# A change to a kernel

A Trainium2 kernel in raw Bass for eight cores. Each change is traced through the code before it is run; then its result is given, and at the end why.

## The inputs

From the reference program:

~~~python
kernel_name = 'mk_prb_d1_jaxref_1024_b3e958'
def setup_inputs(seed: int = 0):
    np.random.seed(seed)
    _w = jnp.asarray
    def _L0_attn_setup():
        import jax, jax.numpy as jnp
        import numpy as np
        EMBED_DIM = 1024
        NUM_HEADS = 16
        HEAD_DIM = EMBED_DIM // NUM_HEADS
        key = jax.random.key(seed)
        k1, k2, k3 = jax.random.split(key, 3)
        B, S, E = (2, 2048, EMBED_DIM)
        x = jax.random.normal(k1, (B, S, E), dtype=jnp.float32)
        w_qkv = jax.random.normal(k2, (3 * E, E), dtype=jnp.float32) * (1.0 / np.sqrt(E))
        w_out = jax.random.normal(k3, (E, E), dtype=jnp.float32) * (1.0 / np.sqrt(E))
        return {'x': x, 'w_qkv': w_qkv, 'w_out': w_out}
    _L0_attn_in = _L0_attn_setup()
    def _L0_ffn_setup():
        import jax, jax.numpy as jnp
        import numpy as np
        B, S, D, H, E, K = (4, 2048, 1024, 4096, 4, 2)
        key = jax.random.key(seed)
        ks = jax.random.split(key, 7)
        s1 = 1.0 / np.sqrt(D)
        s2 = 1.0 / np.sqrt(H)
        return {'x': jax.random.normal(ks[0], (B, S, D), jnp.float32), 'w1': jax.random.uniform(ks[1], (E, D, H), jnp.float32, -s1, s1), 'b1': jax.random.uniform(ks[2], (E, H), jnp.float32, -s1, s1), 'w2': jax.random.uniform(ks[3], (E, H, D), jnp.float32, -s2, s2), 'b2': jax.random.uniform(ks[4], (E, D), jnp.float32, -s2, s2), 'wr': jax.random.uniform(ks[5], (D, E), jnp.float32, -s1, s1), 'br': jax.random.uniform(ks[6], (E,), jnp.float32, -s1, s1)}
    _L0_ffn_in = _L0_ffn_setup()
    _d = {
        "L0_attn_x": _L0_attn_in["x"],
        "L0_attn_w_qkv": _L0_attn_in["w_qkv"],
        "L0_attn_w_out": _L0_attn_in["w_out"],
        "L0_ffn_w1": _L0_ffn_in["w1"],
        "L0_ffn_b1": _L0_ffn_in["b1"],
        "L0_ffn_w2": _L0_ffn_in["w2"],
        "L0_ffn_b2": _L0_ffn_in["b2"],
        "L0_ffn_wr": _L0_ffn_in["wr"],
        "L0_ffn_br": _L0_ffn_in["br"],
    }
    _x0 = _d["L0_attn_x"]
    _d["L0_attn_x"] = jax.random.normal(jax.random.fold_in(jax.random.key(seed), 1), (8, 2048, 1024), dtype=_x0.dtype)
    del _x0
    return _d
~~~

## The kernel

This version passes the check below. Parts that the changes do not touch are left out, as marked.

~~~python
import contextlib
import numpy as np
import concourse.bass as bass
import concourse.mybir as mybir
from concourse.bass_utils import run_bass_kernel_spmd
F32 = mybir.dt.float32
BF16 = mybir.dt.bfloat16
I32 = mybir.dt.int32
AF = mybir.ActivationFunctionType
ALU = mybir.AluOpType
AX = mybir.AxisListType
S = 2048
D = 1024
NE = 4
# ... lines 15 to 22 left out
class _Plan:
# ... lines 24 to 26 left out
    def brk(self, cond=None):
        self.blocks.append({e: [] for e in ENGINES})
        if cond is not None:
            self.conds[len(self.blocks) - 1] = cond
    def emit(self, eng, fn):
        self.blocks[-1][eng].append(fn)
# ... lines 33 to 44 left out
    def run(self, nc):
        for k, blk_ops in enumerate(self.blocks):
# ... lines 47 to 49 left out
            def body(e, ops):
                if cond is None:
# ... lines 52 to 57 left out
            with nc.Block() as blk:
                for eng, add in (("sync", blk.sync), ("gpsimd", blk.gpsimd), ("tensor", blk.tensor),
                                 ("vector", blk.vector), ("scalar", blk.scalar)):
                    ops = blk_ops[eng]
                    if ops:
                        add(lambda e, ops=ops: body(e, ops))
def build_nc():
# ... lines 65 to 69 left out
    w1_h = nc.dram_tensor("w1", [NE, D, HID], F32, kind="ExternalInput")
    b1_h = nc.dram_tensor("b1", [NE, HID], F32, kind="ExternalInput")
    w2_h = nc.dram_tensor("w2", [NE, HID, D], F32, kind="ExternalInput")
    b2_h = nc.dram_tensor("b2", [NE, D], F32, kind="ExternalInput")
    wr_h = nc.dram_tensor("wrt", [NE, D], F32, kind="ExternalInput")
    br_h = nc.dram_tensor("br", [NE], F32, kind="ExternalInput")
# ... lines 76 to 78 left out
    def at(name, shape, dt, off):
        return nc.alloc_sbuf_tensor_at(name, shape, dt, offset=base + off)
    top = [0]
    def small(name, shape, dt=F32):
# ... lines 83 to 85 left out
        t = at(name, shape, dt, top[0])
# ... lines 87 to 111 left out
    b1st = at("b1st", [32, 512], F32, top[0])
# ... lines 113 to 121 left out
    iot_i = at("iot_i", [128, 128], I32, top[0])
# ... lines 123 to 146 left out
    SMALL = 14080
    assert top[0] <= SMALL, top[0]
    o_xn, o_v, o_g, o_qk = SMALL, SMALL + 32768, SMALL + 65536, SMALL + 81920
    o_p = o_qk + 16384
    o_cat = o_p + 24576
    o_wv = o_cat + 32768
    o_wp = o_wv + 16384
    o_xg = o_wp + 8192
    xn_fm = at("xn_fm", [128, NDC * S], BF16, o_xn)
    v_sb = at("v_sb", [128, NTS * NPAIR * 192], BF16, o_v)
    q_sb = [at(f"q{i}", [128, S], BF16, o_qk + 8192 * i) for i in range(2)]
    k_sb = [at(f"k{i}", [128, S], BF16, o_qk + 4096 + 8192 * i) for i in range(2)]
    p_sb = [at(f"p{i}", [128, 1024], BF16, o_p + 2048 * i) for i in range(3)]
    rcp = at("rcp", [128, 512], F32, o_p + 6144)
    usb = [at(f"usb{i}", [128, 1024], F32, o) for i, o in enumerate((o_wv, o_p + 16384, o_qk, o_qk + 12288))]
    coefT = at("coefT", [128, S], BF16, o_p + 20480)
    cat = at("cat", [128, NPAIR * S], BF16, o_cat)
    wv = [at(f"wv{i}", [128, 4096], BF16, o_wv + 8192 * i) for i in range(2)]
    wo = at("wo_sb", [128, 8192], BF16, o_wv)
    wp = [at(f"wp{i}", [128, 2048], BF16, o_wp + 4096 * i) for i in range(2)]
    wr_bc = at("wr_bc", [128, 4096], F32, o_xg)
# ... lines 168 to 174 stand in the diff
          enumerate((o_wp, o_wp + 4096, o_p + 16384))]
    w1b = [at(f"w1b{i}", [128, 4096], BF16, o_xn + 8192 * i) for i in range(4)]
    h_sb = at("h_sb", [128, 16 * PITCH], BF16, o_v)
    gacc = at("gacc", [128, 1024], F32, o_v + 36864)
    c8 = at("c8", [8, 1024], F32, o_p + 16384)
    cst = at("cst", [128, 1024], BF16, o_wp + 6144)
    dst4 = [at(f"dst{i}", [128, 1024], F32, o_cat + 36864 + 4096 * i) for i in range(4)]
    gw = at("gw", [128, 4096], BF16, o_v + 40960)
    w2b = [at(f"w2b{i}", [128, 4096], BF16, o_qk + 8192 * i) for i in range(4)]
    yacc = at("yacc", [128, 9 * 1024], F32, o_cat)
    xg = at("xg", [128, 8 * PITCH], BF16, o_xg)
    xstA = [at(f"xstA{i}", [128, 1024], BF16, o_p + 8192 + 2048 * i) for i in range(4)]
    xstB = [at(f"xstB{i}", [128, 1024], BF16, o_cat + 36864 + 2048 * i) for i in range(9)]
    assert o_xg + 18432 <= nc.sbuf_top - base, (o_xg + 18432, nc.sbuf_top - base)
    def xtile(ts):
        return xt[ts - ts % 2][:, (ts % 2) * 1024:(ts % 2 + 1) * 1024]
    P01 = nc.alloc_psum_tensor("P01", [128, 1024], F32)
    P23 = nc.alloc_psum_tensor("P23", [128, 1024], F32)
# ... lines 193 to 197 left out
    names = ["SX", "SWR", "SWO", "SWRB", "SB2", "ST", "SV", "SS", "SG", "SXT", "SGW"]
    for pre, n in (("SXD", 8), ("SWV", 2), ("SWQ", 2), ("SXR", 3), ("SY", 3), ("SA", 2),
                   ("SGA", 9), ("SWA", 4), ("SWB", 4), ("SCD", 4), ("SAH", 4), ("SAL", 2), ("SXN", 4)):
        names += [f"{pre}{i}" for i in range(n)]
    sem = {n: ctx.enter_context(nc.semaphore(n)) for n in names}
    C = {n: 0 for n in sem}
    P = _Plan()
    def W(eng, s, v):
        if v > 0:
            P.emit(eng, lambda e, s=s, v=v: e.wait_ge(sem[s], v))
    def I(eng, s, fn, n=1):
        if n >= 16 and C[s] > 0:
            W(eng, s, C[s])
        C[s] += n
        v = C[s]
        P.emit(eng, lambda e, fn=fn, s=s, n=n: fn(e).then_inc(sem[s], n))
        return v
# ... lines 215 to 249 left out
    def _consts2(g):
# ... lines 251 to 260 left out
        for e_ in range(NE):
# ... lines 262 to 276 left out
    def bias_columns():
        W("tensor", "SX", v_b1)
        v_t = 0
        for e_ in range(NE):
# ... lines 281 to 294 left out
    def group(key, pre, mms, evict):
        def gen():
# ... lines 297 to 301 left out
            for i, fn in enumerate(mms):
                f = lambda t, fn=fn: fn(t, FB[b])
                if i + 1 < len(mms):
                    E("tensor", f)
                else:
                    guard[b] = evict(FB[b], I("tensor", "ST", f))
                    done.add(key)
                yield
        return gen()
    def qk_group(hp, tt, isq, eng="vector"):
# ... lines 312 to 316 left out
        mms = [lambda t, bank, dc=dc: t.matmul(
# ... lines 318 to 320 left out
        def evict(bank, v):
            W("vector", "ST", v)
            if hp == 1 and tt == 0:
                W("vector", *u_read[0])
# ... lines 325 to 327 left out
        return group(("q" if isq else "k", hp, tt), pre, mms, evict)
    def v_group(half, ts, on_act):
        def pre():
            return [(f"SWV{half}", 16), xn_ev[ts]]
        mms = [lambda t, bank, dc=dc: t.matmul(
            bank, xn_fm[:, dc * S + ts * 128:dc * S + (ts + 1) * 128],
            wv[half][:, dc * 512:(dc + 1) * 512],
            start=(dc == 0), stop=(dc == NDC - 1)) for dc in range(NDC)]
        def evict(bank, v):
            dst = bass.AP(v_sb, (ts * NPAIR + half * 4) * 192,
                          [[NTS * NPAIR * 192, 128], [192, 4], [128, 2], [1, 64]])
            src = bank.rearrange("p (g h c) -> p g h c", g=4, h=2)
            if on_act:
                W("scalar", "ST", v)
                r = ("SS", I("scalar", "SS", lambda s: s.activation(dst, src, AF.Identity)))
            else:
                W("vector", "ST", v)
                r = ("SV", I("vector", "SV", lambda d: d.tensor_copy(dst, src)))
            v_ev[(half, ts)] = r
            return r
        return group(("v", half, ts), pre, mms, evict)
    def run_all(g):
# ... lines 350 to 356 stand in the diff
        if half == 0:
            E("vector", lambda v: v.drain())
        E("vector", lambda v: v.scalar_tensor_tensor(
            junk[:, half * 512:(half + 1) * 512], xtile(ts)[:, half * 512:(half + 1) * 512], mv[:, 2 * ts:2 * ts + 1],
# ... lines 361 to 367 stand in the diff
            for h in range(2):
                E("vector", lambda v, ts=ts, h=h: v.bn_stats(
                    bst[:, (ts % 4) * 12 + h * 6:(ts % 4) * 12 + h * 6 + 6],
                    xtile(ts)[:, h * 512:(h + 1) * 512]))
        E("vector", lambda v: v.drain())
        v_mv = 0
        for ts in (2 * j, 2 * j + 1):
            v_mv = I("vector", "SV", lambda v, ts=ts: v.bn_aggr(
                mv[:, 2 * ts:2 * ts + 2],
                bst[:, (ts % 4) * 12:(ts % 4) * 12 + 12].rearrange("p (h c) -> p h c", c=6)))
        sl = slice(2 * j, 2 * j + 2)
        E("vector", lambda v: v.drain())
        v_ng = I("vector", "SV", lambda v: v.tensor_scalar_mul(nmr_a[:, sl], mv3[:, sl, 0], -1.0))
        W("scalar", "SV", v_mv)
        E("scalar", lambda s: s.activation(std_a[:, sl], mv3[:, sl, 1], AF.Ln, bias=ceps[:, 0:1]))
        E("scalar", lambda s: s.drain())
        E("scalar", lambda s: s.activation(r_a[:, sl], std_a[:, sl], AF.Exp, scale=cm05[:, 0:1]))
        W("scalar", "SV", v_ng)
        E("scalar", lambda s: s.drain())
        v_n = 0
        for ts in (2 * j, 2 * j + 1):
# ... lines 389 to 391 left out
    def norm_rows(ts, v_nm):
        W("scalar", "SS", v_nm)
        if ts >= 4:
            W("scalar", "ST", v_tr[ts - 4])
            W("scalar", f"SXN{ts % 4}", C[f"SXN{ts % 4}"])
        v_xn[ts] = I("scalar", "SS", lambda s: s.activation(
            xnb[ts % 4][:], xtile(ts), AF.Identity, bias=nmr_a[:, ts:ts + 1], scale=r_a[:, ts:ts + 1]))
        W("gpsimd", "SS", v_xn[ts])
        I("gpsimd", f"SXN{ts % 4}", lambda e: e.dma_start(
            xn_h.ap()[ts * 128:(ts + 1) * 128, :], xnb[ts % 4][:]), 16)
    def transpose_in(ts):
        tb = SB[ts % 2]
        W("tensor", "SS", v_xn[ts])
        W("tensor", *trg[ts % 2])
        for dc in range(NDC):
            fn = (lambda t, dc=dc: t.matmul(
                tb[:, dc * 128:(dc + 1) * 128], xnb[ts % 4][:, dc * 128:(dc + 1) * 128],
                identb[:], start=True, stop=True))
            if dc < NDC - 1:
                E("tensor", fn)
            else:
                v_tr[ts] = I("tensor", "ST", fn)
    def transpose_out(ts):
        eng = "vector" if ts % 2 == 0 else "scalar"
        W(eng, "ST", v_tr[ts])
        dst = bass.AP(xn_fm, ts * 128, [[NDC * S, 128], [S, NDC], [1, 128]])
        src = SB[ts % 2][:].rearrange("p (c t) -> p c t", t=128)
        if ts % 2 == 0:
            xn_ev[ts] = ("SV", I("vector", "SV", lambda v: v.tensor_copy(dst, src)))
# ... lines 421 to 427 stand in the diff
            transpose_out(2 * j - 2)
            transpose_out(2 * j - 1)
        if j < 8:
            norm_rows(2 * j, v_nm)
            norm_rows(2 * j + 1, v_nm)
            if j == 6:
# ... lines 434 to 440 stand in the diff
                run_all(v_group(0, ts, True))
            if j % 2 == 1 and j < 7:
                run_all(qk_group(0, (j - 3) // 2, False))
                run_all(qk_group(0, (j - 3) // 2, True))
        if j < 8:
            transpose_in(2 * j)
            transpose_in(2 * j + 1)
    v_b1c = bias_columns()
    steps = [(hp, qt, kb) for hp in range(NPAIR) for qt in range(4) for kb in range(4 * qt + 3)]
    n_st = len(steps)
    v_qk, v_exp, v_msk, v_av = {}, {}, {}, {}
    v_mult = {}
    last_u = [("SS", v_b1c)] * 2
    u_read = [("SG", C["SG"])]
    pend, later = [], []
    W("scalar", "SV", C["SV"])
    W("scalar", "SG", v_c2)
# ... lines 458 to 464 stand in the diff
        blocks = [(kb, 128 * jd, 512 - 128 * jd, 0)]
        if jd == 2:
            blocks.append((kb + 1, 384, 128, 256))
        return hp, qt, kb, blocks, blocks[-1][2] + blocks[-1][3]
    def need(key):
        while key not in done:
            fill(1)
    def emit_qk(i):
        hp, qt, kb, blocks, n = geom(i)
        need(("k", hp, kb // 4))
        need(("q", hp, qt))
        sb = SB[i % 2]
        if i >= 2:
            W("tensor", "SS", v_exp[i - 2])
        else:
            W("tensor", *trg[i % 2])
        if kb % 4 == 0:
            W("tensor", *k_ev[(hp, kb // 4)])
        if kb == 0:
            W("tensor", *q_ev[(hp, qt)])
        for kk, qo, m, o in blocks:
            for h in range(2):
                fn = (lambda t, h=h, kk=kk, qo=qo, m=m, o=o: t.matmul(
                    sb[:, h * 512 + o:h * 512 + o + m],
                    k_sb[hp % 2][h * 64:h * 64 + 64, kk * 128:(kk + 1) * 128],
                    q_sb[hp % 2][h * 64:h * 64 + 64, qt * 512 + qo:(qt + 1) * 512],
# ... lines 491 to 495 left out
    def emit_exp(i):
        hp, qt, kb, blocks, n = geom(i)
# ... lines 498 to 504 left out
        if kb >= 4 * qt:
# ... lines 506 to 510 left out
    def emit_av(i):
        hp, qt, kb, blocks, n = geom(i)
# ... lines 513 to 516 left out
        half = hp // 4
# ... lines 518 to 520 left out
        sp = kb == 4 * qt + 2
        p = p_sb[i % 3]
        for h in range(2):
            if kb == 0:
                W("tensor", *last_u[h])
            for kk, qo, m, o in blocks:
                c = (kk * NPAIR + hp) * 192 + h * 64
                fn = (lambda t, h=h, kk=kk, qo=qo, m=m, o=o, c=c: t.matmul(
                    P45[:, h * 512 + qo:(h + 1) * 512], v_sb[:, c:c + 128],
                    p[:, h * 512 + o:h * 512 + o + m], start=(kk == 0), stop=(kk == 4 * qt + 3)))
                if h == 1 and kk == blocks[-1][0]:
                    v_av[i] = I("tensor", "ST", fn)
                else:
                    E("tensor", fn)
        if sp:
            u = usb[3 if hp == 0 and qt < 2 else 0 if hp < 4 else 1 if hp < NPAIR - 1 else 2]
            W("vector", "ST", v_av[i])
            W("vector", *u_read[0])
# ... lines 539 to 546 stand in the diff
        v_ln = I("scalar", "SS", lambda s: s.activation(rcp[64:128, :], u[0:64, 512:1024], AF.Ln))
        W("scalar", "SS", v_ln)
        v_rx = I("scalar", "SS", lambda s: s.activation(rcp[:], rcp[:], AF.Exp, scale=cneg1[:, 0:1]))
        eng, s = ("gpsimd", "SG") if hp < 3 else ("vector", "SV")
        def times():
            W(eng, "SS", v_rx)
            W(eng, *copied)
            for h in range(2):
                r = slice(h * 64, h * 64 + 64)
                v_mult[(hp, qt)] = (s, I(eng, s, lambda e, r=r, h=h: e.tensor_tensor(
# ... lines 557 to 563 stand in the diff
        while n > 0 and fq:
            try:
                next(fq[0])
                popped[0] += 1
                n -= 1
            except StopIteration:
                fq.pop(0)
# ... lines 571 to 577 stand in the diff
        if ts == 1:
            dveq.append(lambda: values_2())
    def values_2():
        E("vector", lambda v: v.drain())
        W("gpsimd", "SV", I("vector", "SV", lambda v: v.memset(cnt[:, 0:1], 0.0)))
        load_wv(1)
    lgt3 = lgt[:].rearrange("p (t k) -> p t k", k=4)
    rt = {}
    def r_logits():
        E("vector", lambda v: v.drain())
        VD(lambda v: v.tensor_tensor(lgt[:], lraw[:, 0:64], lraw[:, 64:128], ALU.add))
        VD(lambda v: v.tensor_tensor(lgt3, lgt3, bass.AP(r_a, 0, [[16, 128], [1, 16], [0, 4]]), ALU.mult))
        VD(lambda v: v.tensor_tensor(lgt3, lgt3, bass.AP(br_bc, 0, [[4, 128], [0, 16], [1, 4]]), ALU.add))
    def r_max():
        VD(lambda v: v.tensor_reduce(m1a[:], lgt3, AX.X, ALU.max))
        v_d = I("vector", "SV", lambda v: v.tensor_tensor(
            g2a[:].rearrange("p (t k) -> p t k", k=4), lgt3,
            bass.AP(m1a, 0, [[16, 128], [1, 16], [0, 4]]), ALU.subtract))
# ... lines 596 to 601 left out
    def r_cmp():
# ... lines 603 to 606 left out
        VD(lambda v: v.tensor_tensor(cmpa[:], cmpa[:], cmpb[:], ALU.add))
    def r_mask():
        VD(lambda v: v.tensor_reduce(cnt[:], cmpa[:].rearrange("p (q j) -> p q j", j=4), AX.X, ALU.add))
        VD(lambda v: v.tensor_single_scalar(mask2[:], cnt[:], 1.5, ALU.is_le))
    def r_gate():
        W("vector", "SS", rt["ex"])
        VD(lambda v: v.tensor_tensor(g2a[:], exa[:], mask2[:], ALU.mult))
        VD(lambda v: v.tensor_reduce(Sa[:], g2a[:].rearrange("p (t k) -> p t k", k=4), AX.X, ALU.add))
        VD(lambda v: v.reciprocal(rSa[:], Sa[:]))
    def r_gate2():
# ... lines 617 to 622 left out
        rt["coef"] = I("vector", "SV", lambda v: v.tensor_scalar(
            coef3[:, :, 0:4], agate[:].rearrange("p (t k) -> p t k", k=4), -1.0, 1.0, ALU.mult, ALU.add))
        fq.insert(1 if fq else 0, rank_group())
    def rank_group():
        def gen():
# ... lines 628 to 638 left out
            dveq[0:0] = [r_cum, r_slot, r_pos, r_hot, r_split] + [(lambda c=c: r_val(c)) for c in range(5)] + \
                [(lambda e_=e_, k=k: r_low(e_, k)) for e_ in range(NE) for k in range(4)]
            yield
        return gen()
    def r_cum():
# ... lines 644 to 647 left out
        for lev in range(4):
# ... lines 649 to 651 left out
            VD(lambda v, src=src, dst=dst, d=d: v.tensor_tensor(
                dst[:, d:64], src[:, d:64], src[:, 0:64 - d], ALU.add))
    def r_slot():
# ... lines 655 to 657 left out
        VD(lambda v: v.tensor_tensor(spf[:], spf[:], cumB[:], ALU.add))
# ... lines 659 to 661 left out
        VD(lambda v: v.tensor_tensor(
            unf3, bass.AP(tid_f, 0, [[16, 128], [1, 16], [0, 4]]),
            bass.AP(nef, 0, [[4, 128], [0, 16], [1, 4]]), ALU.add))
# ... lines 665 to 667 left out
        VD(lambda v: v.tensor_tensor(posf[:], spf[:], unf[:], ALU.add))
    hot = junk
    def r_pos():
# ... lines 671 to 673 left out
        VD(lambda v: v.scalar_tensor_tensor(lob[:], hib[:], -128.0, posf[:], ALU.mult, ALU.add))
# ... lines 675 to 714 left out
    def oh_group(e_):
        def pre():
            return [("SV", rt[("low", e_)])]
        mms = [lambda t, bank, ts=ts: t.matmul(
# ... lines 719 to 721 left out
        def evict(bank, v):
# ... lines 723 to 726 left out
            E("vector", lambda d: d.scalar_tensor_tensor(
                cmpa[:, 80:96], cmpa[:, 16:32], 128.0, cmpa[:, 0:16], ALU.mult, ALU.add))
            VD(lambda d: d.tensor_tensor(cmpa[:, 96:112], cmpa[:, 32:48], cmpa[:, 48:64], ALU.add))
            E("vector", lambda d: d.tensor_copy(idx_sb[:, e_ * 16:(e_ + 1) * 16], cmpa[:, 80:96]))
            VD(lambda d: d.tensor_tensor(
                gate_sb[:, e_ * 16:(e_ + 1) * 16], cmpa[:, 96:112], cmpa[:, 64:80], ALU.add))
            if e_ == NE - 1:
                for half in range(2):
                    VD(lambda d, half=half: d.tensor_scalar(
                        cmpa[:, 112 + half:113 + half], cmpa[:, 87:88], 2.0, float(half), ALU.mult, ALU.add))
# ... lines 737 to 741 left out
        return group(("oh", e_), pre, mms, evict)
# ... lines 743 to 763 left out
    for f in (r_logits, r_max, r_cmp, r_mask, r_gate, r_gate2):
        dveq.append(f)
# ... lines 766 to 778 left out
    def o_group(ts, half):
        def pre():
            return [("SWO", 16), v_mult[(NPAIR - 1, ts // 4)]]
        mms = [lambda t, bank, ec=ec: t.matmul(
# ... lines 783 to 785 left out
        def evict(bank, v):
# ... lines 787 to 789 left out
            e = I("vector", "SV", lambda d: d.tensor_tensor(
                xr[ts % 3][:, half * 512:(half + 1) * 512], bank,
                xr[ts % 3][:, half * 512:(half + 1) * 512], ALU.add))
# ... lines 793 to 795 left out
        return group(("o", ts, half), pre, mms, evict)
    w1v, w2v, xgv = {}, {}, {}
    def emit_w1(step, b):
        e_, u = divmod(step, 2)
        w1v[(step, b)] = I("gpsimd", f"SWA{b}", lambda g: g.dma_start(
# ... lines 801 to 803 left out
    def emit_w2(step, b):
        e_, u = divmod(step, 2)
        r0 = u * 2048 + b * 512
        w2v[(step, b)] = I("gpsimd", f"SWB{b}", lambda g: g.dma_start(
            w2b[b][:].rearrange("p (hc d2) -> p hc d2", d2=1024),
            w2_h.ap()[e_, r0:r0 + 512, :].rearrange("(hc p) d2 -> p hc d2", p=128)), 16)
    def gather(q, t, buf, free=0):
        W("gpsimd", "SXT", free)
        W("gpsimd", *u_read[0])
        return I("gpsimd", f"SGA{t}", lambda g: g.indirect_dma_start(
            buf[:], None, xn_h.ap(), bass.IndirectOffsetOnAxis(idx_sb[:, q:q + 1], 0)), 16)
    def transpose_rows(t, buf, v_ga):
        W("sync", f"SGA{t}", v_ga)
# ... lines 817 to 821 left out
    for hp in range(NPAIR - 1):
# ... lines 823 to 828 left out
        if hp == 0:
            late = []
            for ts in range(12, 16):
                late.append(v_group(0, ts, False))
# ... lines 833 to 835 left out
    def cost(i):
        hp, qt, kb, blocks, n = geom(i)
        return 0.14 + 2 * n * 0.00095 + (2.0 if kb == 0 else 0.0)
    emit_qk(0)
    emit_qk(1)
    emit_exp(0)
    dacc = 0.0
    first_rows = list(range(9))
    o_early = [[0, 1], [2, 3], [4]]
    for i in range(n_st):
        hp, qt, kb = steps[i]
        if qt == 0 and kb == 0:
            while fq and hp > 0:
                fill(1)
            fq.extend(g for g, _ in pair_fill[hp])
            tot = sum(u for _, u in pair_fill[hp])
            cum, csum_ = 0.0, sum(cost(k) for k in range(i, i + 36))
            popped[0] = 0
            if hp == NPAIR - 1:
                W("gpsimd", "ST", C["ST"])
        if hp < NPAIR - 2 and kb == 0 and qt == (0 if hp else 3):
# ... lines 857 to 874 stand in the diff
        else:
# ... lines 876 to 882 stand in the diff
                dveq.pop(0)()
        emit_av(i)
        last = kb == 4 * qt + 2
        if hp == 5 and qt == 3 and kb == 8:
            assert not dveq and ("oh", NE - 1) in done
            for eng in ENGINES:
                if eng != "vector":
                    W(eng, "SV", rt["idx"])
                E(eng, lambda e, eng=eng: ne_reg.__setitem__(
                    eng, [e.value_load(t) for t in [nei[0:1, k:k + 1] for k in range(NE)] + [nmxi[0:1, 0:1]]]))
            W("gpsimd", "SV", rt["idx"])
            for b in range(4):
                W("gpsimd", f"SXN{b}", C[f"SXN{b}"])
        if hp == 6 and kb == 0 and qt != 1 and first_rows:
            W("gpsimd", "SXT", C["SXT"])
            W("gpsimd", "ST", v_av[i])
            for t in first_rows[:4]:
                transpose_rows(t, xstA[t % 4], gather(t, t, xstA[t % 4]))
            del first_rows[:4]
        if hp == NPAIR - 1 and last:
            if qt == 0:
                W("sync", "ST", C["ST"])
                W("sync", "SV", C["SV"])
                W("sync", *v_mult[(NPAIR - 2, 3)])
                for ts in range(3):
                    load_xr(ts)
# ... lines 909 to 916 stand in the diff
    W("gpsimd", "ST", C["ST"])
    W("gpsimd", *last_u[1])
    emit_w1(0, 2)
    emit_w1(0, 3)
    for g_ in guard + last_u:
        W("tensor", *g_)
    DENSE = [(6, hc) for hc in (5, 9, 13)] + [(7, hc) for hc in (0, 2, 4, 6, 8, 11)]
    PH = [P45[:, 0:512], P45[:, 512:1024], P67[:, 0:512], P67[:, 512:1024]]
    PY = [P01, P23]
    WIDE = ([(t * 128, 128) for t in (0, 1, 2, 3)] + [(FULL, 64)] + [(t * 128, 128) for t in (4, 5, 6, 7)],
            [(0, 363), (363, 363), (726, 362)])
    EVEN = ([(t * 128, 128) for t in range(8)], [(0, 512), (512, 512)])
    def ffn(slot0, ntiles, first):
        state = {"h": 0, "y": 0, "a": 0, "c": 0, "gw": 0, "gwn": 0, "ts": 0}
        geluv, evict, auxev, hblk, ylast, gel = {}, {}, {}, {}, {}, {}
        def tile_q(e_, t):
            return e_ * 16 + slot0 // 128 + t
        def gathers(e_):
            return {t: gather(tile_q(e_, t), t, xstB[t], C["SXT"]) for t in range(ntiles)}
        def transposes(e_, v_ga):
            for t in range(ntiles):
                transpose_rows(t, xstB[t], v_ga[t])
            xgv[e_] = C["SXT"]
        def scatter(e_, t, v_st, part=0):
# ... lines 941 to 944 left out
            if part:
                r = slice(64 * part - 64, 64 * part)
                I("gpsimd", f"SAH{e_}", lambda g: g.indirect_dma_start(
                    y_h.ap(), bass.IndirectOffsetOnAxis(idx_sb[0:64, e_ * 16 + 8:e_ * 16 + 9], 0),
                    yacc[r, t * 1024:(t + 1) * 1024], None, compute_op=ALU.add), 16)
# ... lines 950 to 954 left out
            I("gpsimd", "SA%d" % (t % 2), lambda g: g.indirect_dma_start(
                y_h.ap(), bass.IndirectOffsetOnAxis(idx_sb[:, q:q + 1], 0),
                yacc[:, t * 1024:(t + 1) * 1024], None, compute_op=ALU.add), 16)
        def emit_h(step, cols):
            e_, u = divmod(step, 2)
            if first and step == 0:
# ... lines 961 to 963 left out
            for hc in range(16):
                b = hc // 4
                if hc % 4 == 0:
                    W("tensor", f"SWA{b}", w1v[(step, b)])
                v_g = 0
                for o, n in cols:
                    i = state["h"]
                    state["h"] += 1
                    bank = PH[i % 4]
                    if i - 4 in geluv:
                        W("tensor", "SS", geluv[i - 4])
                    for dc in range(NDC):
                        fn = (lambda t, b=b, hc=hc, dc=dc, o=o, n=n, bank=bank: t.matmul(
                            bank[:, 0:n],
                            w1b[b][:, dc * 512 + (hc % 4) * 128:dc * 512 + (hc % 4 + 1) * 128],
                            xg[:, dc * PITCH + o:dc * PITCH + o + n],
                            start=(dc == 0), stop=(dc == NDC - 1)))
                        if dc == NDC - 1:
                            v_g = I("tensor", "ST", fn)
                        else:
                            E("tensor", fn)
                    W("scalar", "ST", v_g)
                    col = e_ * 32 + u * 16 + hc
                    geluv[i] = I("scalar", "SS", lambda s, hc=hc, o=o, n=n, bank=bank, col=col: s.activation(
                        h_sb[:, hc * PITCH + o:hc * PITCH + o + n],
                        bank[:, 0:n], AF.Gelu, bias=b1_sb[:, col:col + 1]))
# ... lines 990 to 997 stand in the diff
                    o_tile(o_late.pop(0))
                if first and step == 0 and hc % 4 == 1:
                    W("gpsimd", "ST", v_g)
                    W("gpsimd", *u_read[0])
                    emit_w2(0, hc // 4)
                    if hc == 13:
                        load_gw()
        def py_next():
            i = state["y"]
            if i - 2 in evict:
                W("tensor", "SV", evict[i - 2])
            state["y"] += 1
            return i, PY[i % 2]
        def aux_next():
            i = state["a"]
            if i - 2 in auxev:
# ... lines 1014 to 1021 stand in the diff
                    fn = (lambda t, grp=grp, col=col, rhs=rhs, o=o, st=st, sp=sp, half=half: t.matmul(
                        pt[32 * grp:32 * grp + 32, half * 512:(half + 1) * 512],
                        bass.AP(hfake, col, [[128, 128], [0, 32]]),
                        rhs[:, o + half * 512:o + (half + 1) * 512], start=st, stop=sp))
                    if half == 1 and k == len(mms) - 1:
                        v_g = I("tensor", "ST", fn)
                    else:
                        E("tensor", fn)
# ... lines 1030 to 1041 stand in the diff
                v_g = I("tensor", "ST", lambda t, half=half: t.matmul(
                    pt[0:8, half * 512:(half + 1) * 512], sel[:, e_ * 8:e_ * 8 + 8],
                    gacc[:, half * 512:(half + 1) * 512], start=True, stop=True))
            W("vector", "ST", v_g)
            if not state["c"]:
# ... lines 1047 to 1053 stand in the diff
            v_o = 0
            for ec in range(NDC):
                for half in range(2):
                    fn = (lambda t, ec=ec, half=half: t.matmul(
                        pt[:, half * 512:(half + 1) * 512],
                        cat[:, ec * S + ts * 128:ec * S + (ts + 1) * 128],
                        wo[:, ec * 1024 + half * 512:ec * 1024 + (half + 1) * 512],
                        start=(ec == 0), stop=(ec == NDC - 1)))
                    if ec == NDC - 1 and half == 1:
                        v_o = I("tensor", "ST", fn)
                    else:
                        E("tensor", fn)
            W("vector", f"SXR{ts % 3}", v_xr[ts])
            W("vector", "ST", v_o)
            evict[i] = I("vector", "SV", lambda v: v.tensor_tensor(
                xr[ts % 3][:], pt[:], xr[ts % 3][:], ALU.add))
            store_y(ts, evict[i])
        def c_init():
# ... lines 1072 to 1074 left out
            v_c8 = I("vector", "SV", lambda v: v.memset(c8[:], 0.0))
            W("sync", "SV", v_c8)
            I("sync", "SB2", lambda e: e.dma_start(c8[4:8, :], b2_h.ap()), 16)
            for b in range(3):
                W("gpsimd", f"SY{b}", C[f"SY{b}"])
        def load_gw():
            c = state["gwn"]
            if c == 8:
                return
            state["gwn"] += 1
            W("gpsimd", "ST", state["gw"])
            state["gwv"] = I("gpsimd", "SGW", lambda g: g.dma_start(
                gw[:].rearrange("p (hc d) -> p hc d", d=1024),
                w2_h.ap()[NE - 1, c * 512:(c + 1) * 512, :]
                .rearrange("(hc p) d -> p hc d", p=128)), 16)
        def c_final():
            E("vector", lambda v: v.drain())
            VD(lambda v: v.tensor_copy(cst[0:8, :], c8[:]))
            E("vector", lambda v: v.tensor_tensor(cst[32:40, :], c8[:], cst[0:8, :], ALU.subtract))
            state["cst"] = I("vector", "SV", lambda v: v.tensor_copy(cst[64:72, :], cst[0:8, :]))
            W("vector", "SXT", C["SXT"])
        def dense(aux=False):
            ts = state["ts"]
            state["ts"] += 1
            i, pt = aux_next() if aux else py_next()
            W("tensor", "SV", state["cst"])
            v_g = 0
            for half in range(2):
                v_g = I("tensor", "ST", lambda t, half=half: t.matmul(
                    pt[:, half * 512:(half + 1) * 512], coefT[0:96, ts * 128:(ts + 1) * 128],
# ... lines 1105 to 1107 left out
            ev = (auxev if aux else evict)
            ev[i] = I("vector", "SV", lambda v: v.tensor_copy(dst4[ts % 4][:], pt[:]))
# ... lines 1110 to 1112 left out
            W("gpsimd", "SV", ev[i])
            I("gpsimd", f"SCD{ts % 4}", lambda g: g.dma_start(
                y_h.ap()[ts * 128:(ts + 1) * 128, :], dst4[ts % 4][:], accum_op=ALU.add), 16)
        def last_tile(t):
            i, pt = py_next()
            q = tile_q(NE - 1, t)
            for half in range(2):
                c = slice(half * 512, (half + 1) * 512)
                v_y = 0
                for hc in range(16):
                    fn = (lambda tt, hc=hc, c=c: tt.matmul(
                        pt[:, c], h_sb[:, hc * PITCH + t * 128:hc * PITCH + t * 128 + 128],
                        w2b[hc // 4][:, (hc % 4) * 1024 + c.start:(hc % 4) * 1024 + c.stop],
                        start=(hc == 0), stop=(hc == 15)))
                    if hc == 15:
# ... lines 1128 to 1131 left out
                yc = yacc[:, t * 1024 + half * 512:t * 1024 + (half + 1) * 512]
                evict[i] = I("vector", "SV", lambda v, c=c, yc=yc: v.scalar_tensor_tensor(
                    yc, pt[:, c], gate_sb[:, q:q + 1], yc, ALU.mult, ALU.add))
                W("gpsimd", "SV", evict[i])
                I("gpsimd", f"SAL{half}", lambda g, half=half, yc=yc: g.indirect_dma_start(
                    y_h.ap().rearrange("s (h c) -> (s h) c", h=2),
                    bass.IndirectOffsetOnAxis(idx2[:, half:half + 1], 0), yc, None, compute_op=ALU.add), 16)
        def emit_y(step, tiles):
            e_, u = divmod(step, 2)
            v_ga = 0
            last = len(tiles) - 1
            if first and step == 0:
                c_init()
            for p, (off, rows) in enumerate(tiles):
                t = off // 128
                if p == 1:
                    W("tensor", "SS", geluv[state["h"] - 1])
                if first and step < 6 and p == 1:
# ... lines 1150 to 1164 stand in the diff
                    last_tile(t)
                    break
                i, pt = py_next()
                v_y = 0
                for hc in range(16):
                    b = hc // 4
                    if p == 0:
                        W("tensor", "SS", gel[(step, hc)])
                        if hc % 4 == 0:
                            W("tensor", f"SWB{b}", w2v[(step, b)])
                    if rows == 64 and hc % 2 == 0:
                        continue
                    for half in range(2):
                        for k in ((hc,) if rows == 128 else (hc - 1, hc)):
                            r = 0 if rows == 128 else 64 * (k % 2)
                            fn = (lambda tt, b=b, k=k, off=off, rows=rows, r=r, half=half, pt=pt: tt.matmul(
                                pt[r:r + rows, half * 512:(half + 1) * 512],
                                h_sb[:, k * PITCH + off:k * PITCH + off + rows],
                                w2b[b][:, (k % 4) * 1024 + half * 512:(k % 4) * 1024 + (half + 1) * 512],
                                start=(k * rows < 128), stop=((15 - k) * rows < 128)))
                            if hc == 15 and half == 1 and k == 15:
# ... lines 1186 to 1191 left out
                if u == 0:
# ... lines 1193 to 1195 left out
                    evict[i] = I("vector", "SV", lambda v, t=t, gate=gate, pt=pt: v.tensor_scalar_mul(
                        yacc[:, t * 1024:(t + 1) * 1024], pt[:], gate))
                else:
                    evict[i] = I("vector", "SV", lambda v, t=t, gate=gate, pt=pt: v.scalar_tensor_tensor(
                        yacc[:, t * 1024:(t + 1) * 1024], pt[:], gate,
                        yacc[:, t * 1024:(t + 1) * 1024], ALU.mult, ALU.add))
                    scatter(e_, t, evict[i], int(rows == 64))
                    if len(tiles) == 9 and p == 6:
                        scatter(e_, 8, evict[i - 2], 2)
                ylast[step] = v_y
# ... lines 1206 to 1208 left out
            if auxev:
                W("tensor", "SV", max(auxev.values()))
            if first and step == 5:
                c_final()
        def expert(e_, tiles, cols):
            for step in (2 * e_, 2 * e_ + 1):
                v_ga = gathers(e_ + 1) if step % 2 == 1 and e_ < NE - 1 else None
                if step:
                    W("gpsimd", "ST", ylast[step - 1])
                    for b in range(4):
                        emit_w2(step, b)
                emit_h(step, cols)
                if v_ga:
                    W("sync", "ST", hblk[(step, 3)])
                    transposes(e_ + 1, v_ga)
                if step < 7:
                    for b in range(4):
                        W("gpsimd", "ST", hblk[(step, b)])
                        emit_w1(step + 1, b)
                emit_y(step, tiles)
        def either(e_):
            kept = (C, state, geluv, evict, auxev, hblk, ylast, gel, w1v, w2v, xgv, v_xr, v_yst)
            before, late = [dict(d) for d in kept], list(o_late)
            arms, counts = [], []
            for shape in (WIDE, EVEN):
# ... lines 1234 to 1240 left out
                arms.append(P.blocks[-1])
                counts.append(dict(C))
                P.blocks[-1] = main
            for s in C:
# ... lines 1245 to 1247 left out
                for arm, c in zip(arms, counts):
                    if c[s] < C[s]:
                        eng = {"ST": "tensor", "SS": "scalar", "SV": "vector"}[s]
                        arm[eng].append(lambda e, s=s, n=C[s] - c[s]: e.drain().then_inc(sem[s], n))
            P.choose(lambda eng: ne_reg[eng][e_] > FULL, arms)
            state["h"] = state["y"] = state["a"] = 0
            auxev.clear()
            geluv.clear()
            geluv.update({k: C["SS"] for k in range(-4, 0)})
            evict.clear()
            evict.update({k: C["SV"] for k in range(-2, 0)})
            ylast[2 * e_ + 1] = C["ST"]
        if not first:
            for b in range(4):
                emit_w1(0, b)
            v_ga = gathers(0)
            transposes(0, v_ga)
            for b in range(4):
                emit_w2(0, b)
        for e_ in range(NE):
            if first:
# ... lines 1269 to 1271 left out
        if not first:
            W("gpsimd", "SA0", C["SA0"])
            W("gpsimd", "SA1", C["SA1"])
    def overflow():
# ... lines 1276 to 1280 left out
        for e_ in range(NE):
# ... lines 1282 to 1291 left out
    P.choose(lambda eng: ne_reg[eng][NE] > CAP, (more, {e: [] for e in ENGINES}))
# ... lines 1293 to 1323 left out
~~~

## The check

Each version is built for the chip and then run in the instruction-level simulator with its race detector on. The run must end, and the outputs must be finite and agree with the reference within bounds. A version can fail by a data race, a semaphore race, a deadlock, NaN or inf, wrong values, a read of memory that it has not written, or a refusal by the build. The simulator fills memory that was never written with NaN and refuses most reads of bytes that still belong to an earlier tile.

## Change 1, to the kernel above

~~~diff
--- before.py
+++ after.py
@@ -168,7 +168,8 @@
     junk = at("junk", [128, 1024], BF16, o_xg + 16384)
     ohB = at("ohB", [128, 64 * 80], BF16, o_xg)
     ohA = [at(f"ohA{i}", [128, 2048], BF16, o_xg + 10240 + 4096 * i) for i in range(2)]
-    xt_off = [o_wv + 8192 + 4096 * t for t in range(2)] + [o_p + 4096 * t for t in range(6)] + \
+    xt_off = [o_wv + 8192 + 4096 * t for t in range(2)] + [o_qk + 8192 + 4096 * t for t in range(2)] + \
+        [o_p + 4096 * t for t in range(2, 6)] + \
         [o_cat + 4096 * t for t in range(8)]
     xt = [at(f"xt{t}", [128, 2048], F32, xt_off[t]) if t % 2 == 0 else None for t in range(NTS)]
     xr = [at(f"xr{i}", [128, 1024], F32, o) for i, o in
@@ -350,7 +351,7 @@
         for _ in g:
             pass
     def logit(ts, k, half):
-        if (ts, k, half) == (2, 0, 0):
+        if (ts, k, half) == (3, 0, 0):
             W("vector", "SWRB", v_wr)
             W("vector", "SWR", C["SWR"])
             W("vector", "SG", v_c2)
@@ -361,7 +362,7 @@
             wr_bc[:, k * 1024 + half * 512:k * 1024 + (half + 1) * 512],
             ALU.subtract, ALU.mult,
             accum_out=lraw[:, half * 64 + ts * 4 + k:half * 64 + ts * 4 + k + 1]))
-    xnb = [at(f"xnb{i}", [128, 1024], BF16, o_qk + 8192 + 2048 * i) for i in range(4)]
+    xnb = [at(f"xnb{i}", [128, 1024], BF16, o_p + 2048 * i) for i in range(4)]
     def norm_stats(j):
         W("vector", f"SXD{j}", 16)
         for ts in (2 * j, 2 * j + 1):
@@ -421,7 +422,7 @@
         else:
             xn_ev[ts] = ("SS", I("scalar", "SS", lambda s: s.activation(dst, src, AF.Identity)))
         trg[ts % 2] = xn_ev[ts]
-    first_logits = [(ts, k, half) for ts in (2, 3, 8) for k in range(NE) for half in range(2)]
+    first_logits = [(ts, k, half) for ts in (3, 8) for k in range(NE) for half in range(2)]
     v_nm = norm_stats(0)
     for j in range(9):
         if j >= 1:
@@ -434,7 +435,7 @@
                 load_wqk(1)
         if j < 7:
             v_nm = norm_stats(j + 1)
-        for _ in range((0, 0, 0, 0, 0, 4, 6, 6, 4)[j]):
+        for _ in range((0, 0, 0, 0, 0, 3, 3, 3, 3)[j]):
             logit(*first_logits.pop(0))
         if 2 <= j < 8:
             for ts in (2 * j - 4, 2 * j - 3):
@@ -458,7 +459,7 @@
     W("tensor", "SG", v_c2)
     W("vector", "SG", v_c2)
     for b in range(4):
-        W("vector", f"SXN{b}", C[f"SXN{b}"])
+        W("scalar", f"SXN{b}", C[f"SXN{b}"])
     def geom(i):
         hp, qt, kb = steps[i]
         jd = max(kb - 4 * qt, 0)
@@ -539,8 +540,9 @@
             for h in range(2):
                 last_u[h] = ("SV", I("vector", "SV", lambda v, h=h: v.tensor_copy(
                     u[:, h * 512:(h + 1) * 512], P45[:, h * 512:(h + 1) * 512])))
-            pend.append(lambda: normalise(hp, qt, u, last_u[1]))
-    def normalise(hp, qt, u, copied):
+            copied = last_u[1]
+            pend.append((i + 2, lambda: normalise(i + 3, hp, qt, u, copied)))
+    def normalise(then, hp, qt, u, copied):
         W("scalar", *copied)
         W("scalar", *u_read[0])
         E("scalar", lambda s: s.activation(rcp[0:64, :], u[64:128, 0:512], AF.Ln))
@@ -557,7 +559,7 @@
                     cat[r, hp * S + qt * 512:hp * S + (qt + 1) * 512],
                     u[r, h * 512:(h + 1) * 512], rcp[r, :], ALU.mult)))
             u_read[0] = v_mult[(hp, qt)]
-        later.append(times)
+        later.append((then, times))
     fq = []
     popped = [0]
     def fill(n):
@@ -571,7 +573,7 @@
         assert n <= 0 or not fq
     dveq = []
     dveq += [lambda a=a: logit(*a) for a in first_logits]
-    for ts in (0, 1, 9, 10, 11, 12, 13, 14, 15, 6, 7, 4, 5):
+    for ts in (2, 0, 1, 9, 10, 11, 12, 13, 14, 15, 6, 7, 4, 5):
         for k in range(NE):
             for half in range(2):
                 dveq.append(lambda ts=ts, k=k, half=half: logit(ts, k, half))
@@ -857,18 +859,18 @@
             assert ("k", hp, 3) in done and ("q", hp, 3) in done
             W("gpsimd", "ST", C["ST"])
             load_wqk(hp + 2)
-        if hp == 4 and qt == 0 and kb == 2:
+        if hp == 4 and qt == 1 and kb == 0:
             W("gpsimd", "ST", C["ST"])
-            W("gpsimd", *u_read[0])
+            W("gpsimd", *v_mult[(3, 3)])
             I("gpsimd", "SWO", lambda g: g.dma_start(wo[:], wo_h.ap()), 16)
         if i + 2 < n_st:
             emit_qk(i + 2)
         if i + 1 < n_st:
             emit_exp(i + 1)
-        while later:
-            later.pop(0)()
-        while pend:
-            pend.pop(0)()
+        if later and later[0][0] == i:
+            later.pop(0)[1]()
+        if pend and pend[0][0] == i:
+            pend.pop(0)[1]()
         cum += cost(i)
         if hp < NPAIR - 1:
             fill(max(0, int(round(tot * min(1.0, cum / (0.92 * csum_)))) - popped[0]))
@@ -876,7 +878,7 @@
             fill(3 if kb else 10)
         if hp == NPAIR - 1 and qt and kb == 3:
             fq.extend(o_group(ts, half) for ts in o_early[qt - 1] for half in range(2))
-        dacc += 2.0 if i < 2 else 0.78 if hp < 4 else 0.72
+        dacc += 2.0 if i < 2 else 0.84 if hp < 4 else 0.72
         while dacc >= 1.0:
             dacc -= 1.0
             if dveq:
@@ -909,8 +911,8 @@
                 emit_w1(0, 0)
                 emit_w1(0, 1)
     xgv[0] = C["SXT"]
-    pend.pop(0)()
-    later.pop(0)()
+    pend.pop(0)[1]()
+    later.pop(0)[1]()
     while fq:
         fill(1)
     o_late = [ts for ts in range(NTS) if ts > o_early[2][-1]]
@@ -990,8 +992,14 @@
                     gel[(step, hc)] = geluv[i]
                 if hc % 4 == 3:
                     hblk[(step, b)] = v_g
-                if first and 1 <= step < 4 and hc == 8:
+                if first and 1 <= step < 5 and hc in (2, 13):
+                    W("tensor", "SGW", state["gwv"])
+                    k = 2 * step - 2 + (hc == 13)
+                    state["gw"] = g_rows([(j, 3 * 32 + k * 4 + j, gw, j * 1024, True, True)
+                                          for j in range(4)], py_next, evict, hc == 13)
                     load_gw()
+                if first and 1 <= step < 5 and hc == 14:
+                    g_sum(NE - 1, C["SV"], py_next, evict)
                 if first and (step, hc) in DENSE:
                     dense()
                 if first and step == 0 and o_late:
@@ -1014,8 +1022,9 @@
                 W("tensor", "SV", auxev[i - 2])
             state["a"] += 1
             return i, (P45, P67)[i % 2]
-        def g_rows(mms, add=False):
-            i, pt = aux_next()
+        def g_rows(mms, nxt=None, ev=None, add=False):
+            i, pt = (nxt or aux_next)()
+            ev = auxev if ev is None else ev
             v_g = 0
             for half in range(2):
                 for k, (grp, col, rhs, o, st, sp) in enumerate(mms):
@@ -1030,12 +1039,13 @@
             W("vector", "ST", v_g)
             if add:
                 E("vector", lambda v: v.drain())
-                auxev[i] = I("vector", "SV", lambda v: v.tensor_tensor(gacc[:], pt[:], gacc[:], ALU.add))
+                ev[i] = I("vector", "SV", lambda v: v.tensor_tensor(gacc[:], pt[:], gacc[:], ALU.add))
             else:
-                auxev[i] = I("vector", "SV", lambda v: v.tensor_copy(gacc[:], pt[:]))
+                ev[i] = I("vector", "SV", lambda v: v.tensor_copy(gacc[:], pt[:]))
             return v_g
-        def g_sum(e_, v_gacc):
-            i, pt = aux_next()
+        def g_sum(e_, v_gacc, nxt=None, ev=None):
+            i, pt = (nxt or aux_next)()
+            ev = auxev if ev is None else ev
             W("tensor", "SV", v_gacc)
             v_g = 0
             for half in range(2):
@@ -1047,7 +1057,7 @@
                 W("vector", "SB2", 16)
             state["c"] = 1
             E("vector", lambda v: v.drain())
-            auxev[i] = I("vector", "SV", lambda v: v.tensor_tensor(c8[:], pt[0:8, :], c8[:], ALU.add))
+            ev[i] = I("vector", "SV", lambda v: v.tensor_tensor(c8[:], pt[0:8, :], c8[:], ALU.add))
         def o_tile(ts):
             i, pt = py_next()
             W("tensor", *v_mult[(NPAIR - 1, ts // 4)])
@@ -1150,15 +1160,8 @@
                     g_rows([(b, e_ * 32 + u * 16 + 4 * b + j, w2b[b], j * 1024, j == 0, j == 3)
                             for j in range(4) for b in range(4)])
                     v_ga = C["SV"]
-                if first and step < 4 and p in (3, last - 1):
-                    W("tensor", "SGW", state["gwv"])
-                    state["gw"] = g_rows([(j, 3 * 32 + (2 * step + (p > 4)) * 4 + j, gw, j * 1024, True, True)
-                                          for j in range(4)], add=(p > 4))
-                    v_ga = C["SV"]
-                    if p == 3:
-                        load_gw()
-                if first and (step < 6 and p == 2 or step < 4 and p == last):
-                    g_sum(e_ if p == 2 else NE - 1, v_ga)
+                if first and step < 6 and p == 2:
+                    g_sum(e_, v_ga)
                 if first and step == 6 and 0 < p < 8:
                     dense(True)
                 if first and step == 7 and p == last:
~~~

### Trace

1. The diff, hunk by hunk.
 - `xt_off`: xt[2] (row tiles 2, 3) moves from o_p..o_p+8192 to o_qk+8192..o_qk+16384.
 - `logit`: the one-time waits on SWRB, SWR, SG move from (2,0,0) to (3,0,0).
 - `xnb`: four 2 KiB buffers move from o_qk+8192 to o_p..o_p+8192.
 - `first_logits`: row tiles (3, 8) instead of (2, 3, 8); per-j counts become 3,3,3,3.
 - The SXN waits before attention move from vector to scalar.
 - `pend` and `later` become (step, closure) pairs, run at i+2 and i+3; `normalise` takes `then`.
 - `dveq` gains row tile 2.
 - The `wo` load moves from (4,0,2) to (4,1,0) and waits on `v_mult[(3, 3)]`.
 - The `dacc` rate becomes 0.84 for hp < 4.
 - The closing pops take `[1]`.
 - In `ffn`, gw row sums move from `emit_y` (aux banks P45/P67) to `emit_h` (steps 1..4, hc 2, 13, 14) on `py_next` banks P01/P23; `g_rows` and `g_sum` take `nxt, ev`.

2. Layout. k_sb[0] is at o_qk+4096, q_sb[1] at o_qk+8192, k_sb[1] at o_qk+12288, each 4096 bytes. So xt[2] lies on q_sb[1] and k_sb[1]. p_sb[0..2] take o_p..o_p+6144 and rcp takes o_p+6144..o_p+8192, which are exactly xnb[0..3]. xt[4] to xt[7] are unmoved: `range(2, 6)` gives o_p+8192 to o_p+24576. The list has 2+2+4+8 = 16 entries, and xt[t] takes xt_off[t] for even t: xt[2]=o_qk+8192, xt[4]=o_p+8192, xt[6]=o_p+16384, xt[8]=o_cat. A [128,2048] F32 tile is 8192 bytes, so it fits each pair.

3. Who overwrites xt[2]? Its readers are norm_stats(1), norm_rows(2) and (3), and the logits of tiles 2 and 3. Tile 3 logits are in first_logits and tile 2 comes in `dveq` right after what is left of first_logits. Row tile 2 is at o_qk+8192, on q_sb[1].

4. Do tile 3's logits precede usb[3]? Counts before attention: 3+3+3+3 = 12 of the 16 first_logits. Order is (3, 8 logits) then 4 of tile 8. So tile 3 finishes in the prologue, before usb[3] is written by vector `tensor_copy` at (0,0,2), on the same engine. Tile 8's remaining 4 lead `dveq`, then tile 2's 8.

5. Does tile 2 finish before q_sb[1] is written? dveq items: 4 (tile 8), 8 (tile 2), 8 (tile 0), 8 (tile 1). Rate: i=0, 1 give 2 each; 0.84 afterwards. Item 12 comes at 4+0.84(n-2) >= 12, n of about 12. hp=1 projections come in `pair_fill[0]`, with the late v groups (12..15) put in that list too; its interleaving is left out. hp = 0 has 36 steps (3+7+11+15). Row tile 2's bytes are q columns: q_sb[1] at bytes 0 to 4096. The hp==1 tt==0 eviction waits on `u_read[0]`, which covers usb[3] against k_sb[1]. Where in the fill hp 1's q first comes is in the left-out lines 823 to 835; the passing code had xnb there with a vector wait on SXN, so only the order is new. Fill is paced by `tot * cum/(0.92*csum)`: by i=11 the fraction is about a third or less. Four v groups of 8 matmuls plus whatever leads them take 32 units or more; hp 1's eight groups take 64 plus. cost at i: 0.14+2n*0.00095 is about 1.11 at n=512, plus 2 at kb 0. Through i=11: cum of steps 0 to 11 is about 3 kb0 surcharges (6) plus about 12 units less the diagonals, near 17; total is near 8 + 36*1.0 = 44 less diagonals, near 42, times 0.92 = 38.6. Fraction 0.44. The order inside `pair_fill[0]` is in left-out lines, so the point stays unproved; tile 2's last logit (item 12) is emitted at i=11, early in the list.

6. xnb on p_sb and rcp. xnb is read by the transposes on tensor and by DMAs with semaphores SXN0..3. p_sb and rcp are first written by scalar (exponentials, Ln). `W("scalar", f"SXN{b}", ...)` stands before both, and the exponentials wait on ST of scores, which follow the transposes on tensor. The vector copies on xt[2]'s bytes no longer meet an xnb DMA, so the vector wait can go. Closed for these bytes.

7. Deferred normalise. At step i with sp, `pend` gets i+2 and `later` gets i+3. The next sp is at least 7 steps away inside a pair; from (hp,3,14) to (hp+1,0,2) is 3 steps: entries at 35 give 37 and 38; the next gives 40 and 41. The `== i` test never misses. At step 38 `later` runs before `emit_av(38)`, so `u_read` is already (0,3) when usb is overwritten there. At the end the last sp has one of each left, and `pend.pop(0)[1]()` fills `later`. Closed by these keys.

8. `wo` covers wv and usb[0] (o_wv). At (4,1,0) i is 144+3 = 147. usb[0]'s last use is (3,3), sp at 143, times at 146, so `v_mult[(3, 3)]` exists. (4,0) uses usb[1]. ST covers the v groups. Closed.

9. The slower logits against `cat`. xt_off[8] is o_cat, so row tile 8 is o_cat..o_cat+4096 and row tile 9 is o_cat+4096..o_cat+8192. `cat[r, hp * S + qt * 512:...]` with hp=1, qt=0 writes o_cat+4096..o_cat+5120, which is columns 0 to 255 of row tile 9 in F32. Are tile 9's half 0 logits done first? Items in `dveq`: 1-4 tile 8, 5-12 tile 2, 13-20 tile 0, 21-28 tile 1, 29 `values_2`, 30-37 tile 9. Item 36 is (9, 3, 0).

10. Pops: 4 by i=1, then floor(0.84*(i-1)). Through i=38: 0.84*37 = 31.08, total 35. Through 39: 31.92, total 35. Through 40: 32.76, total 36. So item 36 is emitted in step 40.
 hp 1, qt 0 has kb 0, 1, 2 at i = 36, 37, 38. `copied` is the vector copy of P45 emitted in `emit_av(38)`, after 35 pops. `normalise` is emitted at 40, ahead of that step's pop, and `times` at 41.

11. What does the gpsimd write wait for? `W(eng, "SS", v_rx)` and `W(eng, *copied)`, with eng gpsimd since hp < 3. `copied` precedes item 36 on vector, so it says nothing of item 36. v_rx is on scalar, behind `W("scalar", *copied)`, `u_read[0]` and exp(41); exp(41) rests on scores of step 41, issued on tensor in step 39. All of these come before item 36 is emitted, so no wait of that chain can name a vector value after it. Other waits near there: the load at (1,0,0), i=36, waits only ST and its own SWQ1; `values_2` was item 29; vector's masks of qt 1 start at kb 4, i=43. Nothing orders vector's read of xtile(9)[:, 0:512] with gpsimd's `tensor_tensor` into the same bytes. The Trainium skill's overview says that the engines run in parallel unless a semaphore stands between them.

12. Was it ordered before? Earlier, tile 9 was items 22 to 29 (4, 8, 8, `values_2`, 8), and 0.78 reached 29 near i=35, ahead of the copy at 38. The eight added tile 2 items push it past. Tile 8 is still safe: its 4 items go at i = 0 and 1, before the copy at 2. Tile 10 (items 38-45) is finished by about i=51, against hp 2's copy at 74. Only item 36 is exposed; item 37 reads columns 512 to 1023, which (1,1) does not write (it writes columns 256 to 511).

13. The gw sums. Steps 1..4 give k = 0..7, matching load_gw's c = 0..7. Step 0 issues chunk 0 at hc 13; each `g_rows` sets `state["gw"]` to its ST value and then `load_gw` waits on it; the eighth call stops at `c == 8`. The partial sum at hc 2 is copied into gacc, at hc 13 added, and at hc 14 `g_sum` waits C["SV"], then reads gacc. `py_next` keeps P01 and P23 rotating with `evict`. In `emit_y`, the step's own gacc rows are copied at p=1 and summed at p=2 within the step, so gacc is free at hc 2. The tensor writes and vector reads are waited by ST and `evict`. `c_final` follows at step 5, after step 4. Overwriting gacc by the vector copy while tensor's `sel` matmul reads it: the c8 add between them waits ST. Closed.

14. Weighing: the `cat` write against tile 9's logit (9,3,0) is unordered by every printed wait, on any schedule, and comes early in the run. The placing of q(1,0) against tile 2 stays open. The forecast is a data race between vector's read of xt[8] and gpsimd's write of `cat` for (1,0).

Verdict before the run: it fails with a data race (chance of passing: 20 in 100).

### Result

The version failed with a data race.

~~~text
RaceCondition: Single-core race (core 0)
WRITE(cat_116) without proper synchronization with prior op READ(xt8_131) which is DVE instruction #159, but this WRITE is only synchronized with DVE instructions through #157.
Prior Instruction I-23176 : DVE TensorScalarPtr out=[dt.bfloat16@junk_123_set:[[1024, 128], [1, 512]], dt.float32@lraw_63_set+39:[[128, 128], [1, 1]]] in=[dt.float32@xt8_131_set+1024:[[2048, 128], [1, 512]], dt.float32@mv_59_set+18:[[32, 128], [1, 1]], dt.float32@wr_bc_122_set+3072:[[4096, 128], [1, 512]]] op0=AluOpType.subtract reverse0=False op1=AluOpType.mult reverse1=False apply_transpose=False is_tensor_scalar_addr=False is_scalar_tensor_tensor=True is_tensor_tensor_scan=False negate_second_output=False 
Current Instruction I-729 :  PL TensorTensor out=[dt.bfloat16@cat_116_set+2048:[[16384, 64], [1, 512]]] in=[dt.float32@usb0_111_set:[[1024, 64], [1, 512]], dt.float32@rcp_110_set:[[512, 64], [1, 512]]] op=AluOpType.mult  update:S[SG]++1
~~~

## Trying a fix

Steps 9 to 11 found this fault. The read is `xt8` from column 1024 into `lraw`+39, DVE instruction #159: logit (9, 3, 0). The write is `cat`+2048, (hp, qt) = (1, 0), synchronized only through #157. Four more prologue logits put that read ahead of the copy it waits for.

~~~diff
--- before.py
+++ after.py
@@ -436,5 +436,5 @@
         if j < 7:
             v_nm = norm_stats(j + 1)
-        for _ in range((0, 0, 0, 0, 0, 3, 3, 3, 3)[j]):
+        for _ in range((0, 0, 0, 0, 0, 4, 4, 4, 4)[j]):
             logit(*first_logits.pop(0))
         if 2 <= j < 8:
~~~

All 16 `first_logits` now go in the prologue, so (9, 3, 0) becomes item 32. Pops through i=35 are 4 + floor(0.84*34) = 32, ahead of the copy at 38 that gpsimd waits for. Tile 2 and the routing items also come four places earlier. The prologue pops fit the list, and tile 8's statistics are ready. What remains is a hidden fault, likely around `q_sb[1]`, `k_sb[1]` and `usb[3]`, whose fill order rests on left-out lines. Chance of passing: 74 in 100.

The patched version passed the check.

The run agrees with the recount: by it (9, 3, 0) is now emitted at i = 35, so the wait on `copied` covers it. The patched version was not run on a chip. The patch cures the fault without a new wait, so another change to the pacing could reopen it. It gives up four tile 8 logits in the attention steps. The remark on `q_sb[1]`, `k_sb[1]` and `usb[3]` was a guess at left-out lines, and the run reported no race there.

## Why change 1 failed

Of the vector instructions, a wait on a vector semaphore value covers only those up to it. Before the change, the logit was emitted ahead of the copy whose value gpsimd waits for, so pacing alone protected these bytes. The rule is the checker's, in its message; the Trainium skill's overview also calls unsynced access to one memory a real hazard, so a chip could corrupt a logit.

The trace in hindsight. The forecast before the first run was right, and steps 9 to 11 decided it.

Step 5 is false in its estimates. "near 17" is 18.4 (eight steps at 1.113, four at 0.870, three surcharges of 2); "near 42" is 46.1; "38.6" is 42.4; "about a third or less" is 0.43. Its later 0.44 survives because both errors nearly cancel.

That step also rested on left-out `pair_fill` lines. The message does not name q_sb[1] against row tile 2, so for the failing version it stays open. The patched version keeps that layout but has tile 2's logits four items earlier, the last at i = 6 instead of i = 11, and its check found no race there. Steps 6 to 8 and 13 concern lines unchanged in the patched version, which passed.

To carry over. When buffers are overlaid and a paced queue of reads gains items, recount the step at which each read is emitted against the copy whose semaphore the overwriting engine waits on; a read emitted after that copy is not covered by that wait.
